# Top MLP run chunk by chunk inside the group pipeline on two shared PSUM banks, with some late outer-product quads moved to the Vector engine

A Trainium2 kernel in raw Bass, reviewed for correctness before it was run.

## The reference

~~~python
import numpy as np
import jax
import jax.numpy as jnp
def _softmax(x, axis=-1):
    return jax.nn.softmax(x, axis=axis)
def _gelu(x):
    return jax.nn.gelu(x, approximate=True)
def _silu(x):
    return jax.nn.silu(x)
def _sigmoid(x):
    return jax.nn.sigmoid(x)
def _layernorm(x, axis=-1, eps=1e-05):
    m = jnp.mean(x, axis=axis, keepdims=True)
    v = jnp.var(x, axis=axis, keepdims=True)
    return (x - m) / jnp.sqrt(v + eps)
def _scatter_add(tgt, idx, src, axis=0):
    return tgt.at[idx].add(src)
def _segment_sum(src, seg, n):
    return jax.ops.segment_sum(src, seg, n)
kernel_name = 'mk_dlrm_tower_d1_rec_r8_2b36f3'
def setup_inputs(seed: int=0):
    np.random.seed(seed)
    _w = jnp.asarray
    def _rec_inputs():
        import jax
        import jax.numpy as jnp
        _tk = jax.random.key(seed)
        dense_ctx = jax.random.normal(jax.random.fold_in(_tk, 190), (2048, 16), jnp.float32)
        ids = jnp.stack([jax.random.randint(jax.random.fold_in(_tk, 200 + f), (2048,), 0, v, jnp.int32) for f, v in enumerate([1250, 12500, 1000, 12500, 1250, 1250, 12500, 12500, 1000, 12500, 1250, 12500, 1250, 12500, 1000, 1000])], axis=1)
        tbl_0 = 0.05 * jax.random.normal(jax.random.fold_in(_tk, 500 + 0), (1250, 256), jnp.float32)
        tbl_1 = 0.05 * jax.random.normal(jax.random.fold_in(_tk, 500 + 1), (12500, 256), jnp.float32)
        tbl_2 = 0.05 * jax.random.normal(jax.random.fold_in(_tk, 500 + 2), (1000, 256), jnp.float32)
        tbl_3 = 0.05 * jax.random.normal(jax.random.fold_in(_tk, 500 + 3), (12500, 256), jnp.float32)
        tbl_4 = 0.05 * jax.random.normal(jax.random.fold_in(_tk, 500 + 4), (1250, 256), jnp.float32)
        tbl_5 = 0.05 * jax.random.normal(jax.random.fold_in(_tk, 500 + 5), (1250, 256), jnp.float32)
        tbl_6 = 0.05 * jax.random.normal(jax.random.fold_in(_tk, 500 + 6), (12500, 256), jnp.float32)
        tbl_7 = 0.05 * jax.random.normal(jax.random.fold_in(_tk, 500 + 7), (12500, 256), jnp.float32)
        tbl_8 = 0.05 * jax.random.normal(jax.random.fold_in(_tk, 500 + 8), (1000, 256), jnp.float32)
        tbl_9 = 0.05 * jax.random.normal(jax.random.fold_in(_tk, 500 + 9), (12500, 256), jnp.float32)
        tbl_10 = 0.05 * jax.random.normal(jax.random.fold_in(_tk, 500 + 10), (1250, 256), jnp.float32)
        tbl_11 = 0.05 * jax.random.normal(jax.random.fold_in(_tk, 500 + 11), (12500, 256), jnp.float32)
        tbl_12 = 0.05 * jax.random.normal(jax.random.fold_in(_tk, 500 + 12), (1250, 256), jnp.float32)
        tbl_13 = 0.05 * jax.random.normal(jax.random.fold_in(_tk, 500 + 13), (12500, 256), jnp.float32)
        tbl_14 = 0.05 * jax.random.normal(jax.random.fold_in(_tk, 500 + 14), (1000, 256), jnp.float32)
        tbl_15 = 0.05 * jax.random.normal(jax.random.fold_in(_tk, 500 + 15), (1000, 256), jnp.float32)
        _rk = jax.random.fold_in(_tk, 7)
        W_top1 = 0.125 * jax.random.normal(jax.random.fold_in(_tk, 801), (64, 512), jnp.float32)
        W_top2 = 0.0441942 * jax.random.normal(jax.random.fold_in(_tk, 802), (512, 256), jnp.float32)
        W_top3 = 0.0625 * jax.random.normal(jax.random.fold_in(_tk, 803), (256, 1), jnp.float32)
        b_top1 = jnp.zeros((512,), jnp.float32)
        b_top2 = jnp.zeros((256,), jnp.float32)
        return (dense_ctx, ids, tbl_0, tbl_1, tbl_2, tbl_3, tbl_4, tbl_5, tbl_6, tbl_7, tbl_8, tbl_9, tbl_10, tbl_11, tbl_12, tbl_13, tbl_14, tbl_15, W_top1, b_top1, W_top2, b_top2, W_top3)
    dense_ctx, ids, tbl_0, tbl_1, tbl_2, tbl_3, tbl_4, tbl_5, tbl_6, tbl_7, tbl_8, tbl_9, tbl_10, tbl_11, tbl_12, tbl_13, tbl_14, tbl_15, W_top1, b_top1, W_top2, b_top2, W_top3 = _rec_inputs()
    def _L0_rec_setup():
        import jax, jax.numpy as jnp
        import numpy as np
        B, F, E = (512, 16, 256)
        N_LAYERS = 3
        key = jax.random.key(seed)
        k1, k2, k3 = jax.random.split(key, 3)
        x = jax.random.normal(k1, (B, F, E), dtype=jnp.float32)
        Ws = jax.random.normal(k2, (N_LAYERS, F, F * F), dtype=jnp.float32) * 0.05
        bs = jax.random.normal(k3, (N_LAYERS, F), dtype=jnp.float32) * 0.05
        return {'x': x, 'Ws': Ws, 'bs': bs}
    _L0_rec_all = _L0_rec_setup()
    _L0_rec_in = {k: v for k, v in _L0_rec_all.items() if k in ('Ws', 'bs')}
    del _L0_rec_all
    return {'dense_ctx': dense_ctx, 'ids': ids, 'tbl_0': tbl_0, 'tbl_1': tbl_1, 'tbl_2': tbl_2, 'tbl_3': tbl_3, 'tbl_4': tbl_4, 'tbl_5': tbl_5, 'tbl_6': tbl_6, 'tbl_7': tbl_7, 'tbl_8': tbl_8, 'tbl_9': tbl_9, 'tbl_10': tbl_10, 'tbl_11': tbl_11, 'tbl_12': tbl_12, 'tbl_13': tbl_13, 'tbl_14': tbl_14, 'tbl_15': tbl_15, 'W_top1': W_top1, 'b_top1': b_top1, 'W_top2': W_top2, 'b_top2': b_top2, 'W_top3': W_top3, 'L0_rec_Ws': _L0_rec_in['Ws'], 'L0_rec_bs': _L0_rec_in['bs']}
def reference(dense_ctx, ids, tbl_0, tbl_1, tbl_2, tbl_3, tbl_4, tbl_5, tbl_6, tbl_7, tbl_8, tbl_9, tbl_10, tbl_11, tbl_12, tbl_13, tbl_14, tbl_15, W_top1, b_top1, W_top2, b_top2, W_top3, L0_rec_Ws, L0_rec_bs):
    import jax
    import jax.numpy as jnp
    def _L0_rec_ref(x, Ws, bs):
        import jax, jax.numpy as jnp
        import numpy as np
        B, F, E = (512, 16, 256)
        N_LAYERS = 3
        B_, F_, E_ = x.shape
        n_layers = Ws.shape[0]
        xk = x
        outs = []
        for i in range(n_layers):
            z = jnp.einsum('bfe,bge->bfge', x, xk).reshape(B_, F_ * F_, E_)
            z = jnp.swapaxes(z, 1, 2)
            z = jnp.einsum('bcl,oc->bol', z, Ws[i]) + bs[i][None, :, None]
            z = jax.nn.relu(z)
            z = jnp.sum(z, axis=-1)
            outs.append(z)
            xk = jnp.broadcast_to(z[:, :, None], (B_, F_, E_))
        return jnp.concatenate(outs, axis=1)
    e = jnp.stack([tbl_0[ids[:, 0]], tbl_1[ids[:, 1]], tbl_2[ids[:, 2]], tbl_3[ids[:, 3]], tbl_4[ids[:, 4]], tbl_5[ids[:, 5]], tbl_6[ids[:, 6]], tbl_7[ids[:, 7]], tbl_8[ids[:, 8]], tbl_9[ids[:, 9]], tbl_10[ids[:, 10]], tbl_11[ids[:, 11]], tbl_12[ids[:, 12]], tbl_13[ids[:, 13]], tbl_14[ids[:, 14]], tbl_15[ids[:, 15]]], axis=1)
    z = _L0_rec_ref(e, L0_rec_Ws, L0_rec_bs)
    z = z.reshape(z.shape[0], -1)
    h = jnp.concatenate([z, dense_ctx], axis=1)
    h = jnp.maximum(h @ W_top1 + b_top1, 0.0)
    h = jnp.maximum(h @ W_top2 + b_top2, 0.0)
    y = h @ W_top3
    return y
_drawn_inputs = setup_inputs
def setup_inputs(seed=0):
    import zlib
    import numpy as np
    out = dict(_drawn_inputs(seed))
    spreads = {'b_top1': (0.0, 2.0), 'b_top2': (0.0, 2.0)}
    factors = {'dense_ctx': 8.0}
    for name, (base, spread) in spreads.items():
        noise = np.random.default_rng([zlib.crc32(name.encode()), seed]).standard_normal(out[name].shape)
        drawn = base * np.exp(spread * noise) if base else spread * noise
        out[name] = jnp.asarray(drawn.astype(out[name].dtype))
    for name, factor in factors.items():
        out[name] = (out[name] * factor).astype(out[name].dtype)
    return out
~~~

## The kernel before

This version passed the check below.

~~~python
from contextlib import ExitStack
import numpy as np
import concourse.bass as bass
from concourse import mybir
FP32 = mybir.dt.float32
INT32 = mybir.dt.int32
UINT32 = mybir.dt.uint32
ALU = mybir.AluOpType
ACT = mybir.ActivationFunctionType
AX = mybir.AxisListType
VOCABS = [1250, 12500, 1000, 12500, 1250, 1250, 12500, 12500, 1000, 12500, 1250, 12500, 1250, 12500, 1000, 1000]
P = 128
BATCH = 2048
F = 16
E = 256
LAYERS = 3
EC = E // P
ROWS = P // F
TILES = BATCH // ROWS
QUAD = 4
QUADS = TILES // QUAD
GROUP = 16
SLOTS = GROUP // QUAD
GROUPS = TILES // GROUP
BLOCKS = QUAD * EC * ROWS
WRAP = F + F // 2
SHIFTS = F // 2
PAIRS = SHIFTS * F + F // 2
PAIR_TILES = 2
HALVES = QUAD // PAIR_TILES
LAG1 = SLOTS + 3
LAG2 = 3 * SLOTS + 1
DENSE = 16
HID1, HID2 = 512, 256
CHUNK = 512
CHUNKS = BATCH // CHUNK
CHUNK_TILES = TILES // CHUNKS
H1 = HID1 // P
H2 = HID2 // P
PER_TILE = EC * ROWS
DVE_BLOCKS = (BLOCKS, BLOCKS, BLOCKS, BLOCKS - PER_TILE // 2)
POOL_SLOTS = [j for j in range(SLOTS) if DVE_BLOCKS[j] < BLOCKS]
RELUS0 = QUAD + 1
def at_least(eng, sem, value):
    if not isinstance(value, int) or value > 0:
        eng.wait_ge(sem, value)
def exists(n, count):
    return not isinstance(n, int) or 0 <= n < count
def build(nc, tables, ids_t, id_top, id_base, w_cols, biases, ident, block_ones, own_field,
          unpack_sel, dense_t, w_top1, b_top1, w_top2, b_top2, w_top3, y_out):
    ctx = ExitStack()
    with ctx:
        def sb(name, shape, dt=FP32):
            return ctx.enter_context(nc.sbuf_tensor(name, shape, dt))
        def ps(name, shape):
            return ctx.enter_context(nc.psum_tensor(name, shape, FP32))
        def sem(name):
            return ctx.enter_context(nc.semaphore(name))
        emb = sb("emb", [P, SLOTS, QUAD * E])
        emb_t = sb("emb_t", [P, SLOTS, BLOCKS * WRAP])
        prods = sb("prods", [P, 2, QUAD, EC * ROWS * PAIRS])
        relu0 = sb("relu0", [P, QUAD, PAIRS - F])
        own0 = sb("own0", [P, GROUP, F])
        own_sum0 = sb("own_sum0", [P, GROUP])
        proj = sb("proj", [P, TILES, 2, F])
        outer = sb("outer", [P, 2, 2, QUAD, F * F])
        z_all = sb("z_all", [P, LAYERS, TILES])
        z_diag = sb("z_diag", [P, 2, GROUP * F])
        z_rep = sb("z_rep", [P, 2, GROUP * F])
        ids_sb = sb("ids_sb", [P, TILES], INT32)
        rows_sb = sb("rows_sb", [P, TILES], INT32)
        rows_now = sb("rows_now", [P, GROUP], UINT32)
        id_lim = sb("id_lim", [P, 2], INT32)
        id_lim_f = sb("id_lim_f", [P, 2])
        w_sb = sb("w_sb", [P, LAYERS, EC, 2, 2 * F])
        bias_sb = sb("bias_sb", [P, LAYERS])
        ident_sb = sb("ident_sb", [P, P])
        ones_sb = sb("ones_sb", [P, P])
        own_sb = sb("own_sb", [P, F])
        unpack_sb = sb("unpack_sb", [P, LAYERS, ROWS, LAYERS * F])
        h0 = sb("h0", [LAYERS * F + DENSE, BATCH])
        w1_sb = sb("w1_sb", [LAYERS * F + DENSE, HID1])
        b1_sb = sb("b1_sb", [P, H1])
        w2_sb = sb("w2_sb", [P, H1, HID2])
        b2_sb = sb("b2_sb", [P, H2])
        w3_sb = sb("w3_sb", [P, H2])
        y_sb = sb("y_sb", [1, 2, CHUNK])
        h1 = sb("h1", [P, H1, CHUNK])
        h2 = sb("h2", [P, H2, CHUNK])
        turn_ps = ps("turn_ps", [P, 2, QUAD * E])
        sum_ps = ps("sum_ps", [P, HALVES, 512])
        proj_ps = ps("proj_ps", [P, 512])
        rep_ps = ps("rep_ps", [P, 512])
        ids_in = sem("ids_in")
        consts_in = sem("consts_in")
        top_in = sem("top_in")
        dve_setup = sem("dve_setup")
        rows_ready = sem("rows_ready")
        rows_copied = sem("rows_copied")
        gathered = [sem(f"gathered{j}") for j in range(SLOTS)]
        turned = sem("turned")
        emb_t_ready = sem("emb_t_ready")
        prods_dve = sem("prods_dve")
        squares_ready = sem("squares_ready")
        prods_pool = sem("prods_pool")
        sums_done = sem("sums_done")
        relu0_ready = sem("relu0_ready")
        own_sum_ready = sem("own_sum_ready")
        proj_done = sem("proj_done")
        proj_ready = sem("proj_ready")
        z0_ready = sem("z0_ready")
        z_ready = [None, sem("z_ready1"), sem("z_ready2")]
        diag_ready = [sem(f"diag_ready{k}") for k in range(2)]
        rep_done = [sem(f"rep_done{k}") for k in range(2)]
        rep_ready = [sem(f"rep_ready{k}") for k in range(2)]
        outer_ready = [sem(f"outer_ready{k}") for k in range(2)]
        unpacked = sem("unpacked")
        h0_ready = sem("h0_ready")
        h1_done = sem("h1_done")
        h1_ready = sem("h1_ready")
        h2_done = sem("h2_done")
        h2_ready = sem("h2_ready")
        y_done = sem("y_done")
        y_ready = sem("y_ready")
        y_stored = sem("y_stored")
        N_CONSTS = 6
        N_TOP = 6
        LAST = GROUPS + 4
        def made(g, j):
            return 2 * (g * SLOTS + j + 1)
        def made_pool(g, j):
            return 2 * (g * len(POOL_SLOTS) + len([s for s in POOL_SLOTS if s <= j]))
        def before(g, j, by):
            return g + (j - by) // SLOTS, (j - by) % SLOTS
        def multiply(eng, j, b0, b1, own, done):
            x = emb_t[:, j, :].rearrange("p (n w) -> p n w", w=WRAP)[:, b0:b1, :]
            out = prods[:, j % 2, :, :].rearrange("p t (n k) -> p (t n) k", k=PAIRS)[:, b0:b1, :]
            step = [list(d) for d in x.ap]
            shifted = bass.AP(x.tensor, x.offset + 1, [step[0], step[1], [1, SHIFTS - 1], [1, F]])
            same = own[:, b0:b1, :]
            every = same[:, :, 0:F].rearrange("p n (u f) -> p n u f", u=1).broadcast_to([P, b1 - b0, SHIFTS - 1, F])
            eng.tensor_tensor(out[:, :, F:SHIFTS * F].rearrange("p n (s f) -> p n s f", f=F), every, shifted,
                              ALU.mult).then_inc(done, 1)
            eng.tensor_tensor(out[:, :, SHIFTS * F:], same[:, :, 0:F // 2], x[:, :, F // 2:F], ALU.mult).then_inc(done, 1)
        def quad_waits(eng, g, j):
            eng.wait_ge(emb_t_ready, 2 * (g * SLOTS + j + 1))
            at_least(eng, sums_done, HALVES * (g * SLOTS + j - 1))
        def outer_products(eng, k, g, j):
            if exists(g, GROUPS):
                q = g * SLOTS + j
                eng.wait_ge(rep_ready[k], g + 1)
                at_least(eng, z_ready[k + 1], QUAD * (q - 1))
                y = proj[:, bass.ds(q * QUAD, QUAD), k, :]
                y = y.rearrange("p t (f u) -> p t f u", u=1).broadcast_to([P, QUAD, F, F])
                z = z_rep[:, k, j * QUAD * F:(j + 1) * QUAD * F].rearrange("p (t u f) -> p t u f", u=1, f=F)
                z = z.broadcast_to([P, QUAD, F, F])
                out = outer[:, k, j % 2, :, :].rearrange("p t (f g) -> p t f g", g=F)
                eng.tensor_tensor(out, y, z, ALU.mult).then_inc(outer_ready[k], 1)
        def spread(eng, k, g):
            if exists(g, GROUPS):
                if k == 0:
                    eng.wait_ge(z0_ready, g + 1)
                else:
                    eng.wait_ge(z_ready[1], (g + 1) * GROUP)
                at_least(eng, rep_ready[k], g)
                z = z_all[:, k, bass.ds(g * GROUP, GROUP)].rearrange("p (t u) -> p t u", u=1).broadcast_to([P, GROUP, F])
                m = own_sb[:].rearrange("p (u f) -> p u f", u=1).broadcast_to([P, GROUP, F])
                eng.tensor_tensor(z_diag[:, k, :].rearrange("p (t f) -> p t f", f=F), z, m, ALU.mult).then_inc(diag_ready[k], 1)
        block = ctx.enter_context(nc.Block())
        @block.sync
        def _(sp):
            sp.dma_start(ids_sb[:], ids_t).then_inc(ids_in, 16)
            sp.dma_start(id_lim[:, 0:1], id_top).then_inc(ids_in, 16)
            sp.dma_start(id_lim[:, 1:2], id_base).then_inc(ids_in, 16)
            sp.dma_start(ident_sb[:], ident).then_inc(consts_in, 16)
            sp.dma_start(w_sb[:], w_cols).then_inc(consts_in, 16)
            sp.dma_start(bias_sb[:], biases).then_inc(consts_in, 16)
            sp.dma_start(ones_sb[:], block_ones).then_inc(consts_in, 16)
            sp.dma_start(own_sb[:], own_field).then_inc(consts_in, 16)
            sp.dma_start(unpack_sb[:], unpack_sel).then_inc(consts_in, 16)
            sp.dma_start(h0[LAYERS * F:, :], dense_t).then_inc(top_in, 16)
            sp.dma_start(w1_sb[:], w_top1).then_inc(top_in, 16)
            sp.dma_start(b1_sb[:], b_top1).then_inc(top_in, 16)
            sp.dma_start(w2_sb[:], w_top2).then_inc(top_in, 16)
            sp.dma_start(b2_sb[:], b_top2).then_inc(top_in, 16)
            sp.dma_start(w3_sb[:], w_top3).then_inc(top_in, 16)
            for c in range(CHUNKS):
                sp.wait_ge(y_ready, c + 1)
                sp.dma_start(y_out[:, c * CHUNK:(c + 1) * CHUNK], y_sb[:, c % 2, :]).then_inc(y_stored, 16)
                sp.wait_ge(y_stored, 16 * (c + 1))
        @block.gpsimd
        def _(pool):
            pool.wait_ge(rows_ready, 1)
            def take_rows(g, j):
                if exists(g, GROUPS):
                    q = g * SLOTS + j
                    at_least(pool, turned, q - SLOTS + 1)
                    at_least(pool, gathered[j], g * QUAD * 16)
                    nc.gpsimd.tensor_copy(rows_now[:, j * QUAD:(j + 1) * QUAD],
                                          rows_sb[:, bass.ds(q * QUAD, QUAD)].bitcast(UINT32)).then_inc(rows_copied, 1)
            def rows_taken(g, j):
                if exists(g, GROUPS):
                    pool.wait_ge(rows_copied, g * SLOTS + j + 1)
            def gather(g, j):
                if exists(g, GROUPS):
                    for i in range(QUAD):
                        nc.gpsimd.indirect_dma_start(
                            out=emb[:, j, i * E:(i + 1) * E], out_offset=None, in_=tables,
                            in_offset=bass.IndirectOffsetOnAxis(ap=rows_now[:, j * QUAD + i:j * QUAD + i + 1], axis=0),
                        ).then_inc(gathered[j], 16)
            def products(g, j):
                if exists(g, GROUPS) and j in POOL_SLOTS:
                    quad_waits(pool, g, j)
                    multiply(nc.gpsimd, j, DVE_BLOCKS[j], BLOCKS, emb_t[:, j, :].rearrange("p (n w) -> p n w", w=WRAP), prods_pool)
            def step(g):
                for j in range(SLOTS):
                    take_rows(g + 1, j)
                    rows_taken(g + 1, j)
                    g1, j1 = before(g, j, -1)
                    products(g1, j1)
                    outer_products(nc.gpsimd, 1, *before(g, j, LAG2))
                    gather(g + 1, j)
                    outer_products(nc.gpsimd, 0, *before(g, j, LAG1))
            for j in range(SLOTS):
                take_rows(0, j)
            rows_taken(0, SLOTS - 1)
            for j in range(SLOTS):
                gather(0, j)
            pool.wait_ge(consts_in, N_CONSTS * 16)
            products(0, 0)
            for g in range(4):
                step(g)
            with pool.Fori(4, GROUPS - 1) as g:
                step(g)
            for g in range(GROUPS - 1, LAST):
                step(g)
        @block.vector
        def _(dve):
            dve.wait_ge(ids_in, 3 * 16)
            nc.vector.tensor_copy(id_lim_f[:], id_lim[:]).then_inc(dve_setup, 1)
            dve.wait_ge(dve_setup, 1)
            nc.vector.tensor_scalar(rows_sb[:], ids_sb[:], 0.0, id_lim_f[:, 0:1], ALU.max, ALU.min).then_inc(dve_setup, 1)
            dve.wait_ge(dve_setup, 2)
            nc.vector.tensor_scalar(rows_sb[:], rows_sb[:], id_lim_f[:, 1:2], None, ALU.add).then_inc(rows_ready, 1)
            dve.wait_ge(consts_in, N_CONSTS * 16)
            def finish0(g):
                if exists(g, GROUPS):
                    dve.wait_ge(relu0_ready, RELUS0 * SLOTS * (g + 1))
                    nc.vector.tensor_reduce(own_sum0[:], own0[:], AX.X, ALU.add).then_inc(own_sum_ready, 1)
                    dve.wait_ge(own_sum_ready, g + 1)
                    z = z_all[:, 0, bass.ds(g * GROUP, GROUP)]
                    nc.vector.scalar_tensor_tensor(out=z, in0=z, scalar=2.0, in1=own_sum0[:],
                                                   op0=ALU.mult, op1=ALU.add).then_inc(z0_ready, 1)
            def products(g, j):
                if exists(g, GROUPS):
                    quad_waits(dve, g, j)
                    multiply(nc.vector, j, 0, DVE_BLOCKS[j], turn_ps[:, j % 2, :].rearrange("p (n f) -> p n f", f=F), prods_dve)
            def step(g):
                for j in range(SLOTS):
                    products(*before(g, j, -1))
                    if j == 0:
                        spread(nc.vector, 1, g - 3)
                        finish0(g - 1)
                    if j == 1:
                        spread(nc.vector, 0, g - 1)
            products(0, 0)
            for g in range(4):
                step(g)
            with dve.Fori(4, GROUPS - 1) as g:
                step(g)
            for g in range(GROUPS - 1, LAST):
                step(g)
        @block.scalar
        def _(act):
            act.wait_ge(consts_in, N_CONSTS * 16)
            def take_turned(g, j):
                if exists(g, GROUPS):
                    q = g * SLOTS + j
                    act.wait_ge(turned, q + 1)
                    at_least(act, prods_dve, made(g - 1, j))
                    if j in POOL_SLOTS:
                        at_least(act, prods_pool, made_pool(g - 1, j))
                    at_least(act, proj_done, g)
                    src = turn_ps[:, j % 2, :].rearrange("p (n f) -> p n f", f=F)
                    out = emb_t[:, j, :].rearrange("p (n w) -> p n w", w=WRAP)
                    nc.scalar.copy(out[:, :, 0:F], src).then_inc(emb_t_ready, 1)
                    nc.scalar.copy(out[:, :, F:WRAP], src[:, :, 0:F // 2]).then_inc(emb_t_ready, 1)
            def squares(g, j):
                if exists(g, GROUPS):
                    q = g * SLOTS + j
                    act.wait_ge(emb_t_ready, 2 * (q + 1))
                    at_least(act, sums_done, HALVES * (q - 1))
                    out = prods[:, j % 2, :, :].rearrange("p t (n k) -> p (t n) k", k=PAIRS)[:, :, 0:F]
                    nc.scalar.square(out, emb_t[:, j, :].rearrange("p (n w) -> p n w", w=WRAP)[:, :, 0:F]).then_inc(squares_ready, 1)
            def take_proj(g):
                if exists(g, GROUPS):
                    act.wait_ge(proj_done, g + 1)
                    nc.scalar.copy(proj[:, bass.ds(g * GROUP, GROUP), :, :],
                                   proj_ps[:].rearrange("p (k t f) -> p t k f", k=2, f=F)).then_inc(proj_ready, 1)
            def relu_pairs(g, j):
                if exists(g, GROUPS):
                    q = g * SLOTS + j
                    for i in range(QUAD):
                        h, t = i // PAIR_TILES, i % PAIR_TILES
                        act.wait_ge(sums_done, HALVES * q + h + 1)
                        nc.scalar.activation(relu0[:, i, :], sum_ps[:, h, t * PAIRS + F:(t + 1) * PAIRS], ACT.Relu,
                                             bias=bias_sb[:, 0:1], accum_out=z_all[:, 0, bass.ds(q * QUAD + i, 1)]).then_inc(relu0_ready, 1)
                    at_least(act, own_sum_ready, g)
                    own = sum_ps[:, :, 0:PAIR_TILES * PAIRS].rearrange("p h (t k) -> p h t k", k=PAIRS)[:, :, :, 0:F]
                    nc.scalar.activation(own0[:, j * QUAD:(j + 1) * QUAD, :].rearrange("p (h t) f -> p h t f", h=HALVES), own,
                                         ACT.Relu, bias=bias_sb[:, 0:1]).then_inc(relu0_ready, 1)
            def relu_outer(k, g, j):
                if exists(g, GROUPS):
                    q = g * SLOTS + j
                    act.wait_ge(outer_ready[k], q + 1)
                    for i in range(QUAD):
                        x = outer[:, k, j % 2, i, :]
                        nc.scalar.activation(x, x, ACT.Relu, bias=bias_sb[:, k + 1:k + 2],
                                             accum_out=z_all[:, k + 1, bass.ds(q * QUAD + i, 1)]).then_inc(z_ready[k + 1], 1)
            def take_rep(k, g):
                if exists(g, GROUPS):
                    act.wait_ge(rep_done[k], g + 1)
                    at_least(act, outer_ready[k], g * SLOTS)
                    nc.scalar.copy(z_rep[:, k, :], rep_ps[:, 0:GROUP * F]).then_inc(rep_ready[k], 1)
            def step(g):
                for j in range(SLOTS):
                    relu_pairs(*before(g, j, 1))
                    take_turned(*before(g, j, -2))
                    squares(*before(g, j, -1))
                    if j == 3:
                        take_rep(0, g - 1)
                    if j == 1:
                        take_rep(1, g - 3)
                    relu_outer(0, *before(g, j, LAG1 + 1))
                    relu_outer(1, *before(g, j, LAG2 + 1))
                    if j == 2:
                        take_proj(g)
            take_turned(0, 0)
            take_turned(0, 1)
            squares(0, 0)
            for g in range(4):
                step(g)
            with act.Fori(4, GROUPS - 1) as g:
                step(g)
            for g in range(GROUPS - 1, LAST):
                step(g)
            act.wait_ge(top_in, N_TOP * 16)
            for c in range(CHUNKS):
                act.wait_ge(unpacked, c + 1)
                nc.scalar.copy(h0[0:LAYERS * F, c * CHUNK:(c + 1) * CHUNK], rep_ps[0:LAYERS * F, :]).then_inc(h0_ready, 1)
                for i in range(H1):
                    act.wait_ge(h1_done, c * H1 + i + 1)
                    if c > 0:
                        act.wait_ge(h2_done, c * H2)
                    nc.scalar.activation(h1[:, i, :], turn_ps[:, i // 2, i % 2 * 512:(i % 2 + 1) * 512], ACT.Relu,
                                         bias=b1_sb[:, i:i + 1]).then_inc(h1_ready, 1)
                for i in range(H2):
                    act.wait_ge(h2_done, c * H2 + i + 1)
                    if c > 0:
                        act.wait_ge(y_done, c)
                    nc.scalar.activation(h2[:, i, :], sum_ps[:, i, :], ACT.Relu, bias=b2_sb[:, i:i + 1]).then_inc(h2_ready, 1)
                act.wait_ge(y_done, c + 1)
                if c >= 2:
                    act.wait_ge(y_stored, 16 * (c - 1))
                nc.scalar.copy(y_sb[:, c % 2, :], proj_ps[0:1, :]).then_inc(y_ready, 1)
        @block.tensor
        def _(pe):
            pe.wait_ge(consts_in, N_CONSTS * 16)
            def turn(g, j):
                if exists(g, GROUPS):
                    q = g * SLOTS + j
                    pe.wait_ge(gathered[j], (g + 1) * QUAD * 16)
                    at_least(pe, emb_t_ready, 2 * (q - 1))
                    at_least(pe, prods_dve, made(*before(g, j, 2)))
                    for i in range(QUAD * EC):
                        last = nc.tensor.transpose(turn_ps[:, j % 2, i * P:(i + 1) * P], emb[:, j, i * P:(i + 1) * P], ident_sb[:])
                    last.then_inc(turned, 1)
            def sum_pairs(g, j):
                if exists(g, GROUPS):
                    q = g * SLOTS + j
                    pe.wait_ge(squares_ready, q + 1)
                    pe.wait_ge(prods_dve, made(g, j))
                    if j in POOL_SLOTS:
                        pe.wait_ge(prods_pool, made_pool(g, j))
                    for h in range(HALVES):
                        at_least(pe, relu0_ready, RELUS0 * q)
                        x = prods[:, j % 2, h * PAIR_TILES:(h + 1) * PAIR_TILES, :]
                        x = x.rearrange("p t (c r k) -> p c r t k", c=EC, r=ROWS)
                        for c in range(EC):
                            for odd in range(2):
                                for s in range(ROWS // 2):
                                    last = nc.tensor.matmul(
                                        sum_ps[s * 2 * F:(s + 1) * 2 * F, h, 0:PAIR_TILES * PAIRS], w_sb[:, 0, c, odd, :],
                                        x[:, c, 2 * s + odd, :, :], start=c == 0 and odd == 0, stop=c == EC - 1 and odd == 1)
                        last.then_inc(sums_done, 1)
            def project(g):
                if exists(g, GROUPS):
                    pe.wait_ge(emb_t_ready, 2 * SLOTS * (g + 1))
                    at_least(pe, proj_ready, g)
                    x = emb_t[:].rearrange("p q (t c r w) -> p c r (q t) w", t=QUAD, c=EC, r=ROWS)
                    for k in range(2):
                        for c in range(EC):
                            for odd in range(2):
                                for s in range(ROWS // 2):
                                    last = nc.tensor.matmul(
                                        proj_ps[s * 2 * F:(s + 1) * 2 * F, k * GROUP * F:(k + 1) * GROUP * F],
                                        w_sb[:, k + 1, c, odd, :], x[:, c, 2 * s + odd, :, 0:F],
                                        start=c == 0 and odd == 0, stop=c == EC - 1 and odd == 1)
                    last.then_inc(proj_done, 1)
            def repeat_z(k, g):
                if exists(g, GROUPS):
                    pe.wait_ge(diag_ready[k], g + 1)
                    if k == 0:
                        at_least(pe, rep_ready[1], g - 1)
                    else:
                        pe.wait_ge(rep_ready[0], min(g + 2, GROUPS) if isinstance(g, int) else g + 2)
                    nc.tensor.matmul(rep_ps[:, 0:GROUP * F], ones_sb[:], z_diag[:, k, :], start=True, stop=True).then_inc(rep_done[k], 1)
            def step(g):
                for j in range(SLOTS):
                    turn(*before(g, j, -2))
                    if j == 1:
                        repeat_z(1, g - 3)
                    if j == 2:
                        repeat_z(0, g - 1)
                    sum_pairs(g, j)
                    if j == 1:
                        project(g)
            turn(0, 0)
            turn(0, 1)
            for g in range(4):
                step(g)
            with pe.Fori(4, GROUPS - 1) as g:
                step(g)
            for g in range(GROUPS - 1, LAST):
                step(g)
            pe.wait_ge(top_in, N_TOP * 16)
            pe.wait_ge(z_ready[2], TILES)
            pe.wait_ge(rep_ready[1], GROUPS)
            for c in range(CHUNKS):
                if c > 0:
                    pe.wait_ge(h0_ready, c)
                for r in range(ROWS):
                    for k in range(LAYERS):
                        last = nc.tensor.matmul(rep_ps[0:LAYERS * F, r * CHUNK_TILES:(r + 1) * CHUNK_TILES], unpack_sb[:, k, r, :],
                                                z_all[:, k, c * CHUNK_TILES:(c + 1) * CHUNK_TILES], start=k == 0, stop=k == LAYERS - 1)
                last.then_inc(unpacked, 1)
                pe.wait_ge(h0_ready, c + 1)
                for i in range(H1):
                    if c > 0:
                        pe.wait_ge(h1_ready, (c - 1) * H1 + i + 1)
                    nc.tensor.matmul(turn_ps[:, i // 2, i % 2 * 512:(i % 2 + 1) * 512], w1_sb[:, i * P:(i + 1) * P],
                                     h0[:, c * CHUNK:(c + 1) * CHUNK], start=True, stop=True).then_inc(h1_done, 1)
                for i in range(H2):
                    if c > 0:
                        pe.wait_ge(h2_ready, (c - 1) * H2 + i + 1)
                    for a in range(H1):
                        pe.wait_ge(h1_ready, c * H1 + a + 1)
                        last = nc.tensor.matmul(sum_ps[:, i, :], w2_sb[:, a, i * P:(i + 1) * P], h1[:, a, :],
                                                start=a == 0, stop=a == H1 - 1)
                    last.then_inc(h2_done, 1)
                if c > 0:
                    pe.wait_ge(y_ready, c)
                for i in range(H2):
                    pe.wait_ge(h2_ready, c * H2 + i + 1)
                    last = nc.tensor.matmul(proj_ps[0:1, :], w3_sb[:, i:i + 1], h2[:, i, :], start=i == 0, stop=i == H2 - 1)
                last.then_inc(y_done, 1)
def shape_constants():
    row_of = np.arange(P) // F
    unpack = np.zeros((ROWS, F, LAYERS, ROWS, LAYERS, F), np.float32)
    for r in range(ROWS):
        for k in range(LAYERS):
            unpack[r, range(F), k, r, k, range(F)] = 1.0
    return dict(
        id_top=np.tile(np.array(VOCABS, np.int32) - 1, ROWS).reshape(P, 1),
        id_base=np.tile(np.cumsum([0] + VOCABS[:-1]).astype(np.int32), ROWS).reshape(P, 1),
        ident=np.eye(P, dtype=np.float32), block_ones=(row_of[:, None] == row_of[None, :]).astype(np.float32),
        own_field=np.tile(np.eye(F, dtype=np.float32), (ROWS, 1)),
        unpack_sel=unpack.reshape(P, LAYERS, ROWS, LAYERS * F))
def kernel(**inputs):
    import concourse.bacc as bacc
    from concourse.bass_utils import run_bass_kernel_spmd
    x = {name: np.asarray(a) for name, a in inputs.items()}
    ids = x["ids"].reshape(ROWS, TILES, F).transpose(0, 2, 1).reshape(P, TILES)
    w = x["L0_rec_Ws"].reshape(LAYERS, F, EC, P).transpose(3, 0, 2, 1)
    w_cols = np.zeros((P, LAYERS, EC, 2, 2 * F), w.dtype)
    w_cols[:, :, :, 0, :F] = w
    w_cols[:, :, :, 1, F:] = w
    dense = x["dense_ctx"].reshape(ROWS, CHUNKS, CHUNK_TILES, DENSE).transpose(3, 1, 0, 2).reshape(DENSE, BATCH)
    const = shape_constants()
    arrays = {
        "tables": np.concatenate([x[f"tbl_{i}"] for i in range(F)], axis=0),
        "ids_t": ids, "id_top": const["id_top"], "id_base": const["id_base"],
        "w_cols": w_cols, "biases": np.tile(x["L0_rec_bs"].T, (ROWS, 1)),
        "ident": const["ident"], "block_ones": const["block_ones"], "own_field": const["own_field"],
        "unpack_sel": const["unpack_sel"], "dense_t": dense,
        "w_top1": x["W_top1"], "b_top1": x["b_top1"].reshape(H1, P).T,
        "w_top2": x["W_top2"].reshape(H1, P, HID2).transpose(1, 0, 2), "b_top2": x["b_top2"].reshape(H2, P).T,
        "w_top3": x["W_top3"].reshape(H2, P).T,
    }
    arrays = {name: np.ascontiguousarray(a) for name, a in arrays.items()}
    nc = bacc.Bacc("TRN2", target_bir_lowering=False, num_devices=1)
    args = [nc.dram_tensor(name, a.shape, mybir.dt.from_np(a.dtype), kind="ExternalInput").ap() for name, a in arrays.items()]
    y = nc.dram_tensor("y", (1, BATCH), FP32, kind="ExternalOutput").ap()
    build(nc, *args, y)
    r = run_bass_kernel_spmd(nc, [arrays], core_ids=[0])
    got = r.results[0]["y"].reshape(CHUNKS, ROWS, CHUNK_TILES)
    return got.transpose(1, 0, 2).reshape(BATCH, 1)
~~~

## The change

The top network no longer waits for all 256 tiles. Each 512-row chunk runs as soon as its four groups have all three layer outputs, using `rep_ps` and `proj_ps` in turn between pipeline steps. In the tail, where the Vector engine has no pair products left, it takes seven late quads from GpSimd and ScalarE, doing the outer product, bias with ReLU, and sum itself in spent `prods` space. One pair of counters, `top_done` and `top_read`, replaces the seven separate semaphores of the old top network.

~~~diff
--- before.py
+++ after.py
@@ -40,8 +40,15 @@
 PER_TILE = EC * ROWS
 DVE_BLOCKS = (BLOCKS, BLOCKS, BLOCKS, BLOCKS - PER_TILE // 2)
 POOL_SLOTS = [j for j in range(SLOTS) if DVE_BLOCKS[j] < BLOCKS]
 RELUS0 = QUAD + 1
+VECTOR_QUADS = ((59, 62), (52, 54, 57, 59, 62))
+TOP_USES = 2 + H1 + H2
+CHUNK_GROUPS = GROUPS // CHUNKS
+def others(k, q):
+    return q - len([v for v in VECTOR_QUADS[k] if v < q]) if isinstance(q, int) else q
+def on_vector(k, q):
+    return isinstance(q, int) and q in VECTOR_QUADS[k]
 def at_least(eng, sem, value):
     if not isinstance(value, int) or value > 0:
         eng.wait_ge(sem, value)
 def exists(n, count):
@@ -113,15 +120,13 @@
         diag_ready = [sem(f"diag_ready{k}") for k in range(2)]
         rep_done = [sem(f"rep_done{k}") for k in range(2)]
         rep_ready = [sem(f"rep_ready{k}") for k in range(2)]
         outer_ready = [sem(f"outer_ready{k}") for k in range(2)]
-        unpacked = sem("unpacked")
-        h0_ready = sem("h0_ready")
-        h1_done = sem("h1_done")
-        h1_ready = sem("h1_ready")
-        h2_done = sem("h2_done")
-        h2_ready = sem("h2_ready")
-        y_done = sem("y_done")
+        outer_vector = [sem(f"outer_vector{k}") for k in range(2)]
+        relu_vector = [sem(f"relu_vector{k}") for k in range(2)]
+        z_vector = [sem(f"z_vector{k}") for k in range(2)]
+        top_done = sem("top_done")
+        top_read = sem("top_read")
         y_ready = sem("y_ready")
         y_stored = sem("y_stored")
         N_CONSTS = 6
         N_TOP = 6
@@ -144,25 +149,23 @@
             eng.tensor_tensor(out[:, :, SHIFTS * F:], same[:, :, 0:F // 2], x[:, :, F // 2:F], ALU.mult).then_inc(done, 1)
         def quad_waits(eng, g, j):
             eng.wait_ge(emb_t_ready, 2 * (g * SLOTS + j + 1))
             at_least(eng, sums_done, HALVES * (g * SLOTS + j - 1))
-        def outer_products(eng, k, g, j):
-            if exists(g, GROUPS):
-                q = g * SLOTS + j
-                eng.wait_ge(rep_ready[k], g + 1)
-                at_least(eng, z_ready[k + 1], QUAD * (q - 1))
-                y = proj[:, bass.ds(q * QUAD, QUAD), k, :]
-                y = y.rearrange("p t (f u) -> p t f u", u=1).broadcast_to([P, QUAD, F, F])
-                z = z_rep[:, k, j * QUAD * F:(j + 1) * QUAD * F].rearrange("p (t u f) -> p t u f", u=1, f=F)
-                z = z.broadcast_to([P, QUAD, F, F])
-                out = outer[:, k, j % 2, :, :].rearrange("p t (f g) -> p t f g", g=F)
-                eng.tensor_tensor(out, y, z, ALU.mult).then_inc(outer_ready[k], 1)
+        def outer_product(eng, k, g, j, out, done):
+            q = g * SLOTS + j
+            y = proj[:, bass.ds(q * QUAD, QUAD), k, :]
+            y = y.rearrange("p t (f u) -> p t f u", u=1).broadcast_to([P, QUAD, F, F])
+            z = z_rep[:, k, j * QUAD * F:(j + 1) * QUAD * F].rearrange("p (t u f) -> p t u f", u=1, f=F)
+            z = z.broadcast_to([P, QUAD, F, F])
+            eng.tensor_tensor(out.rearrange("p t (f g) -> p t f g", g=F), y, z, ALU.mult).then_inc(done, 1)
         def spread(eng, k, g):
             if exists(g, GROUPS):
                 if k == 0:
                     eng.wait_ge(z0_ready, g + 1)
                 else:
-                    eng.wait_ge(z_ready[1], (g + 1) * GROUP)
+                    eng.wait_ge(z_ready[1], others(0, (g + 1) * SLOTS) * QUAD)
+                    if isinstance(g, int):
+                        at_least(eng, z_vector[0], (g + 1) * SLOTS - others(0, (g + 1) * SLOTS))
                 at_least(eng, rep_ready[k], g)
                 z = z_all[:, k, bass.ds(g * GROUP, GROUP)].rearrange("p (t u) -> p t u", u=1).broadcast_to([P, GROUP, F])
                 m = own_sb[:].rearrange("p (u f) -> p u f", u=1).broadcast_to([P, GROUP, F])
                 eng.tensor_tensor(z_diag[:, k, :].rearrange("p (t f) -> p t f", f=F), z, m, ALU.mult).then_inc(diag_ready[k], 1)
@@ -211,17 +214,23 @@
             def products(g, j):
                 if exists(g, GROUPS) and j in POOL_SLOTS:
                     quad_waits(pool, g, j)
                     multiply(nc.gpsimd, j, DVE_BLOCKS[j], BLOCKS, emb_t[:, j, :].rearrange("p (n w) -> p n w", w=WRAP), prods_pool)
+            def outer_products(k, g, j):
+                if exists(g, GROUPS) and not on_vector(k, g * SLOTS + j):
+                    n = others(k, g * SLOTS + j)
+                    pool.wait_ge(rep_ready[k], g + 1)
+                    at_least(pool, z_ready[k + 1], QUAD * (n - 1))
+                    outer_product(nc.gpsimd, k, g, j, outer[:, k, (n if isinstance(n, int) else j) % 2, :, :], outer_ready[k])
             def step(g):
                 for j in range(SLOTS):
                     take_rows(g + 1, j)
                     rows_taken(g + 1, j)
                     g1, j1 = before(g, j, -1)
                     products(g1, j1)
-                    outer_products(nc.gpsimd, 1, *before(g, j, LAG2))
+                    outer_products(1, *before(g, j, LAG2))
                     gather(g + 1, j)
-                    outer_products(nc.gpsimd, 0, *before(g, j, LAG1))
+                    outer_products(0, *before(g, j, LAG1))
             for j in range(SLOTS):
                 take_rows(0, j)
             rows_taken(0, SLOTS - 1)
             for j in range(SLOTS):
@@ -254,16 +263,31 @@
             def products(g, j):
                 if exists(g, GROUPS):
                     quad_waits(dve, g, j)
                     multiply(nc.vector, j, 0, DVE_BLOCKS[j], turn_ps[:, j % 2, :].rearrange("p (n f) -> p n f", f=F), prods_dve)
+            def whole_quad(k, g, j):
+                if on_vector(k, g * SLOTS + j):
+                    q = g * SLOTS + j
+                    n = VECTOR_QUADS[k].index(q) + 1
+                    x = prods[:, 0, 0, 0:QUAD * F * F].rearrange("p (t n) -> p t n", t=QUAD)
+                    dve.wait_ge(sums_done, HALVES * SLOTS * GROUPS)
+                    dve.wait_ge(rep_ready[k], g + 1)
+                    outer_product(nc.vector, k, g, j, x, outer_vector[k])
+                    dve.wait_ge(outer_vector[k], n)
+                    nc.vector.tensor_scalar(x, x, bias_sb[:, k + 1:k + 2], 0.0, ALU.add, ALU.max).then_inc(relu_vector[k], 1)
+                    dve.wait_ge(relu_vector[k], n)
+                    nc.vector.tensor_reduce(z_all[:, k + 1, q * QUAD:(q + 1) * QUAD], x, AX.X, ALU.add).then_inc(z_vector[k], 1)
             def step(g):
                 for j in range(SLOTS):
                     products(*before(g, j, -1))
                     if j == 0:
                         spread(nc.vector, 1, g - 3)
                         finish0(g - 1)
                     if j == 1:
                         spread(nc.vector, 0, g - 1)
+                    if isinstance(g, int):
+                        whole_quad(0, *before(g, j, LAG1))
+                        whole_quad(1, *before(g, j, LAG2))
             products(0, 0)
             for g in range(4):
                 step(g)
             with dve.Fori(4, GROUPS - 1) as g:
@@ -309,21 +333,24 @@
                     own = sum_ps[:, :, 0:PAIR_TILES * PAIRS].rearrange("p h (t k) -> p h t k", k=PAIRS)[:, :, :, 0:F]
                     nc.scalar.activation(own0[:, j * QUAD:(j + 1) * QUAD, :].rearrange("p (h t) f -> p h t f", h=HALVES), own,
                                          ACT.Relu, bias=bias_sb[:, 0:1]).then_inc(relu0_ready, 1)
             def relu_outer(k, g, j):
-                if exists(g, GROUPS):
-                    q = g * SLOTS + j
-                    act.wait_ge(outer_ready[k], q + 1)
+                if exists(g, GROUPS) and not on_vector(k, g * SLOTS + j):
+                    q = g * SLOTS + j
+                    n = others(k, q)
+                    act.wait_ge(outer_ready[k], n + 1)
                     for i in range(QUAD):
-                        x = outer[:, k, j % 2, i, :]
+                        x = outer[:, k, (n if isinstance(n, int) else j) % 2, i, :]
                         nc.scalar.activation(x, x, ACT.Relu, bias=bias_sb[:, k + 1:k + 2],
                                              accum_out=z_all[:, k + 1, bass.ds(q * QUAD + i, 1)]).then_inc(z_ready[k + 1], 1)
             def take_rep(k, g):
                 if exists(g, GROUPS):
                     act.wait_ge(rep_done[k], g + 1)
-                    at_least(act, outer_ready[k], g * SLOTS)
+                    at_least(act, outer_ready[k], others(k, g * SLOTS))
+                    if isinstance(g, int):
+                        at_least(act, outer_vector[k], g * SLOTS - others(k, g * SLOTS))
                     nc.scalar.copy(z_rep[:, k, :], rep_ps[:, 0:GROUP * F]).then_inc(rep_ready[k], 1)
-            def step(g):
+            def step(g, top=None):
                 for j in range(SLOTS):
                     relu_pairs(*before(g, j, 1))
                     take_turned(*before(g, j, -2))
                     squares(*before(g, j, -1))
@@ -334,36 +361,43 @@
                     relu_outer(0, *before(g, j, LAG1 + 1))
                     relu_outer(1, *before(g, j, LAG2 + 1))
                     if j == 2:
                         take_proj(g)
+                    if j == 0 and top is not None:
+                        top_output(top)
+            def top_bank(c, n):
+                act.wait_ge(top_done, c * TOP_USES + n + 1)
+                return rep_ps if n % 2 == 0 else proj_ps
+            def top_hidden(c):
+                act.wait_ge(top_in, N_TOP * 16)
+                nc.scalar.copy(h0[0:LAYERS * F, c * CHUNK:(c + 1) * CHUNK], top_bank(c, 0)[0:LAYERS * F, :]).then_inc(top_read, 1)
+                for i in range(H1):
+                    nc.scalar.activation(h1[:, i, :], top_bank(c, 1 + i)[:], ACT.Relu, bias=b1_sb[:, i:i + 1]).then_inc(top_read, 1)
+            def top_output(c):
+                for i in range(H2):
+                    nc.scalar.activation(h2[:, i, :], top_bank(c, 1 + H1 + i)[:], ACT.Relu, bias=b2_sb[:, i:i + 1]).then_inc(top_read, 1)
+                if c >= 2:
+                    act.wait_ge(y_stored, 16 * (c - 1))
+                nc.scalar.copy(y_sb[:, c % 2, :], top_bank(c, TOP_USES - 1)[0:1, :]).then_inc(top_read, 1)
+                act.wait_ge(top_read, (c + 1) * TOP_USES)
+                act.sem_inc(y_ready, 1)
             take_turned(0, 0)
             take_turned(0, 1)
             squares(0, 0)
             for g in range(4):
                 step(g)
-            with act.Fori(4, GROUPS - 1) as g:
-                step(g)
-            for g in range(GROUPS - 1, LAST):
-                step(g)
-            act.wait_ge(top_in, N_TOP * 16)
-            for c in range(CHUNKS):
-                act.wait_ge(unpacked, c + 1)
-                nc.scalar.copy(h0[0:LAYERS * F, c * CHUNK:(c + 1) * CHUNK], rep_ps[0:LAYERS * F, :]).then_inc(h0_ready, 1)
-                for i in range(H1):
-                    act.wait_ge(h1_done, c * H1 + i + 1)
-                    if c > 0:
-                        act.wait_ge(h2_done, c * H2)
-                    nc.scalar.activation(h1[:, i, :], turn_ps[:, i // 2, i % 2 * 512:(i % 2 + 1) * 512], ACT.Relu,
-                                         bias=b1_sb[:, i:i + 1]).then_inc(h1_ready, 1)
-                for i in range(H2):
-                    act.wait_ge(h2_done, c * H2 + i + 1)
-                    if c > 0:
-                        act.wait_ge(y_done, c)
-                    nc.scalar.activation(h2[:, i, :], sum_ps[:, i, :], ACT.Relu, bias=b2_sb[:, i:i + 1]).then_inc(h2_ready, 1)
-                act.wait_ge(y_done, c + 1)
-                if c >= 2:
-                    act.wait_ge(y_stored, 16 * (c - 1))
-                nc.scalar.copy(y_sb[:, c % 2, :], proj_ps[0:1, :]).then_inc(y_ready, 1)
+            for c in range(CHUNKS - 1):
+                last = CHUNK_GROUPS * c + 7
+                with act.Fori(4 if c == 0 else last - 2, min(last + 1, GROUPS - 1)) as g:
+                    step(g)
+                if last == GROUPS - 1:
+                    step(last)
+                top_hidden(c)
+                step(last + 1, c)
+            for g in range(GROUPS + 1, LAST):
+                step(g)
+            top_hidden(CHUNKS - 1)
+            top_output(CHUNKS - 1)
         @block.tensor
         def _(pe):
             pe.wait_ge(consts_in, N_CONSTS * 16)
             def turn(g, j):
@@ -414,57 +448,73 @@
                         at_least(pe, rep_ready[1], g - 1)
                     else:
                         pe.wait_ge(rep_ready[0], min(g + 2, GROUPS) if isinstance(g, int) else g + 2)
                     nc.tensor.matmul(rep_ps[:, 0:GROUP * F], ones_sb[:], z_diag[:, k, :], start=True, stop=True).then_inc(rep_done[k], 1)
-            def step(g):
+            def step(g, top=None):
                 for j in range(SLOTS):
                     turn(*before(g, j, -2))
                     if j == 1:
+                        if top is not None:
+                            pe.wait_ge(top_read, (top + 1) * TOP_USES)
                         repeat_z(1, g - 3)
                     if j == 2:
                         repeat_z(0, g - 1)
                     sum_pairs(g, j)
                     if j == 1:
                         project(g)
+                    if j == 0 and top is not None:
+                        top_output(top)
+            def top_bank(c, n):
+                if n >= 2:
+                    pe.wait_ge(top_read, c * TOP_USES + n - 1)
+                return rep_ps if n % 2 == 0 else proj_ps
+            def top_hidden(c):
+                pe.wait_ge(top_in, N_TOP * 16)
+                pe.wait_ge(z_ready[2], others(1, (c + 1) * CHUNK_GROUPS * SLOTS) * QUAD)
+                at_least(pe, z_vector[1], (c + 1) * CHUNK_GROUPS * SLOTS - others(1, (c + 1) * CHUNK_GROUPS * SLOTS))
+                if c < CHUNKS - 1:
+                    pe.wait_ge(rep_ready[0], CHUNK_GROUPS * c + 7)
+                    pe.wait_ge(proj_ready, CHUNK_GROUPS * c + 8)
+                else:
+                    pe.wait_ge(rep_ready[1], GROUPS)
+                out = top_bank(c, 0)
+                for r in range(ROWS):
+                    for k in range(LAYERS):
+                        last = nc.tensor.matmul(out[0:LAYERS * F, r * CHUNK_TILES:(r + 1) * CHUNK_TILES], unpack_sb[:, k, r, :],
+                                                z_all[:, k, c * CHUNK_TILES:(c + 1) * CHUNK_TILES], start=k == 0, stop=k == LAYERS - 1)
+                last.then_inc(top_done, 1)
+                pe.wait_ge(top_read, c * TOP_USES + 1)
+                for i in range(H1):
+                    nc.tensor.matmul(top_bank(c, 1 + i)[:], w1_sb[:, i * P:(i + 1) * P],
+                                     h0[:, c * CHUNK:(c + 1) * CHUNK], start=True, stop=True).then_inc(top_done, 1)
+            def top_output(c):
+                for i in range(H2):
+                    out = top_bank(c, 1 + H1 + i)
+                    for a in range(H1):
+                        pe.wait_ge(top_read, c * TOP_USES + 2 + a)
+                        last = nc.tensor.matmul(out[:], w2_sb[:, a, i * P:(i + 1) * P], h1[:, a, :], start=a == 0, stop=a == H1 - 1)
+                    last.then_inc(top_done, 1)
+                out = top_bank(c, TOP_USES - 1)
+                for i in range(H2):
+                    pe.wait_ge(top_read, c * TOP_USES + 2 + H1 + i)
+                    last = nc.tensor.matmul(out[0:1, :], w3_sb[:, i:i + 1], h2[:, i, :], start=i == 0, stop=i == H2 - 1)
+                last.then_inc(top_done, 1)
             turn(0, 0)
             turn(0, 1)
             for g in range(4):
                 step(g)
-            with pe.Fori(4, GROUPS - 1) as g:
-                step(g)
-            for g in range(GROUPS - 1, LAST):
-                step(g)
-            pe.wait_ge(top_in, N_TOP * 16)
-            pe.wait_ge(z_ready[2], TILES)
-            pe.wait_ge(rep_ready[1], GROUPS)
-            for c in range(CHUNKS):
-                if c > 0:
-                    pe.wait_ge(h0_ready, c)
-                for r in range(ROWS):
-                    for k in range(LAYERS):
-                        last = nc.tensor.matmul(rep_ps[0:LAYERS * F, r * CHUNK_TILES:(r + 1) * CHUNK_TILES], unpack_sb[:, k, r, :],
-                                                z_all[:, k, c * CHUNK_TILES:(c + 1) * CHUNK_TILES], start=k == 0, stop=k == LAYERS - 1)
-                last.then_inc(unpacked, 1)
-                pe.wait_ge(h0_ready, c + 1)
-                for i in range(H1):
-                    if c > 0:
-                        pe.wait_ge(h1_ready, (c - 1) * H1 + i + 1)
-                    nc.tensor.matmul(turn_ps[:, i // 2, i % 2 * 512:(i % 2 + 1) * 512], w1_sb[:, i * P:(i + 1) * P],
-                                     h0[:, c * CHUNK:(c + 1) * CHUNK], start=True, stop=True).then_inc(h1_done, 1)
-                for i in range(H2):
-                    if c > 0:
-                        pe.wait_ge(h2_ready, (c - 1) * H2 + i + 1)
-                    for a in range(H1):
-                        pe.wait_ge(h1_ready, c * H1 + a + 1)
-                        last = nc.tensor.matmul(sum_ps[:, i, :], w2_sb[:, a, i * P:(i + 1) * P], h1[:, a, :],
-                                                start=a == 0, stop=a == H1 - 1)
-                    last.then_inc(h2_done, 1)
-                if c > 0:
-                    pe.wait_ge(y_ready, c)
-                for i in range(H2):
-                    pe.wait_ge(h2_ready, c * H2 + i + 1)
-                    last = nc.tensor.matmul(proj_ps[0:1, :], w3_sb[:, i:i + 1], h2[:, i, :], start=i == 0, stop=i == H2 - 1)
-                last.then_inc(y_done, 1)
+            for c in range(CHUNKS - 1):
+                last = CHUNK_GROUPS * c + 7
+                with pe.Fori(4 if c == 0 else last - 2, min(last + 1, GROUPS - 1)) as g:
+                    step(g)
+                if last == GROUPS - 1:
+                    step(last)
+                top_hidden(c)
+                step(last + 1, c)
+            for g in range(GROUPS + 1, LAST):
+                step(g)
+            top_hidden(CHUNKS - 1)
+            top_output(CHUNKS - 1)
 def shape_constants():
     row_of = np.arange(P) // F
     unpack = np.zeros((ROWS, F, LAYERS, ROWS, LAYERS, F), np.float32)
     for r in range(ROWS):
~~~

## The check

The check is the build for the chip, then a run in the instruction-level simulator with its race detector on. The run must end, and the outputs must be finite and agree with the reference within bounds. The ways it can end:

A. it passes
B. a data race: two accesses to the same memory (SBUF, PSUM or DRAM) that nothing orders, a PSUM bank conflict among them
C. a semaphore race: a wait that different increments can meet, or an increment or clear that is not ordered with a wait and can change what the wait sees
D. deadlock or hang: instructions wait on each other for ever, whether the build finds the cycle, the simulator stops, or the run times out
E. NaN or inf turns up in an output or on the way
F. wrong values: finite, but they differ from the reference by more than the check allows
G. a read of memory that was never written or still holds another tile's data, or an access out of bounds
H. the build refuses the kernel: no space, an operand or instruction that the hardware rules do not allow, or a check of the builder such as low-precision accumulation
I. the chip stops the program with an error

## The review, before the run

**Loop cover.** ACT and PE run steps 0-3, a loop over 4-7, step 8, a loop over 9-11, step 12, a loop over 13-14, then steps 15, 16 and 17-19. That covers 0..19 once each, matching the untouched Vector and GpSimd loops. The highest dynamic GpSimd quads are 4·14+3-13=46 for k=1 and 52 for k=0, below the first moved quads 52 and 59. The symbolic branch of `others` is therefore exact, and `j % 2` equals `n % 2` there.

**Top counters.** PE increments `top_done` 1+4+2+1=8 times per chunk. ACT increments `top_read` 1+4+2+1=8 times, equal to `TOP_USES`. Bank reuse waits for `c * TOP_USES + n - 1`, which is exactly the read of use n-2. The `h1[:, a]` wait of 2+a and the `h2[:, i]` wait of 6+i match.

**rep_ps and proj_ps.**
- Before chunk 0, PE waits for `rep_ready[0]` ≥ 7 and `proj_ready` ≥ 8. These are the reads of the last `repeat_z(0,6)` and `project(7)` in step 7. Chunks 1 and 2 give 11/12 and 15/16.
- Step j=0 touches neither bank outside the top code. At j=1, `pe.wait_ge(top_read, (top + 1) * TOP_USES)` precedes both `repeat_z` and `project`.
- Chunk 3 waits for `rep_ready[1]` ≥ 16, and nothing follows it.

**z_all.** Chunk 0 needs 64 on `z_ready[2]`; quad 15 is reached at ACT step 7, j=1. Layers 0 and 1 are ordered through `spread`, `diag_ready` and PE. Chunk 3 needs (64-5)·4=236 plus `z_vector[1]` ≥ 5, and both totals are reached.

**Compressed outer slots.** GpSimd and ACT use the same n. The wait `QUAD * (n - 1)` is the release of n-2. Example: k=1, q=55 gives n=53 and waits for 208, which is quads 0..51. `z_rep` is protected: `take_rep(0,15)` needs 59 plus one vector product, and `take_rep(1,15)` needs 56 plus four.

**Tail deadlock.**
- The Vector engine does q=52 (k=1) at step 16, j=1. It needs `rep_ready[1]` ≥ 14, which ACT supplies at step 16, j=1, after chunk 2's output.
- That output depends only on PE and on the first y store.
- `take_rep(0,15)` at ACT step 16, j=3 needs quad 59 from Vector step 16, j=2, which needs `rep_ready[0]` ≥ 15.
- `spread(1,15)` at step 18 follows quad 62 at step 17. No cycle found.

**Scratch in prods.** 1024 of 2176 columns are used. `sums_done` ≥ 128 means PE has read every product, and PE had itself waited on all writers. The read-after-write pairs inside a quad are guarded by `outer_vector` and `relu_vector`.

**Least trusted place.** Consecutive `whole_quad` calls share the same x. The next `tensor_tensor` may overwrite x after the previous `tensor_reduce` with no wait on `z_vector`, for example quad 52 (k=1) then quad 59 (k=0). This is only write-after-read on one in-order engine. The Trainium skill (VectorE: DVE Perf Modes) warns of same-engine read-after-write without a semaphore, and every such pair here has one. The next write streams behind the earlier read, so the values are safe. The residual risk is a detector that demands a semaphore even here.

**y output.** ACT waits for its own `top_read` total before `act.sem_inc(y_ready, 1)`, so the store sees finished bytes. `y_sb` reuse waits for `y_stored` ≥ 16·(c-1). `sem_inc` is a call the old version did not use, a small build risk.

**Numerics and shapes.** Add bias, max 0, then a sum over 256 in fp32 equals the ACT ReLU with accumulation. The reduce shape [P,4,256] to [P,4] follows the pattern of `finish0`. `proj`, `bias_sb` and `z_rep` are written and ordered before the Vector reads. SBUF and PSUM allocations are unchanged: 4+2+1+1 banks.

A 75%, B 12%, C 2%, D 4%, E 1%, F 2%, G 1%, H 3%, I 0%

Forecast: A

## The result

The version failed with a data race.

~~~text
RaceCondition: Single-core race (core 0)
WRITE(prods) without proper synchronization with prior op READ(prods) which is DVE instruction #196, but this WRITE is only synchronized with DVE instructions through #195.
Prior Instruction I-1000 : DVE TensorReduce wait:S[relu_vector1]>=1 out=[dt.float32@z_all_set+720:[[768, 128], [1, 4]]] in=[dt.float32@prods_set:[[17408, 128], [256, 4], [1, 256]]] op=AluOpType.add axis=AxisListType.X  update:S[z_vector1]++1
Current Instruction I-1003 : DVE TensorTensor wait:S[rep_ready0]>=15 out=[dt.float32@prods_set:[[17408, 128], [1, 1024]]] in=[dt.float32@proj_set+7552:[[8192, 128], [32, 4], [1, 16], [0, 16]], dt.float32@z_rep_set+192:[[512, 128], [16, 4], [0, 16], [1, 16]]] op=AluOpType.mult  update:S[outer_vector0]++1
~~~

## The repair

A later version passed the same check. Against the failing version:

~~~diff
--- before.py
+++ after.py
@@ -126,7 +126,6 @@
         z_vector = [sem(f"z_vector{k}") for k in range(2)]
         top_done = sem("top_done")
         top_read = sem("top_read")
-        y_ready = sem("y_ready")
         y_stored = sem("y_stored")
         N_CONSTS = 6
         N_TOP = 6
@@ -188,7 +187,7 @@
             sp.dma_start(b2_sb[:], b_top2).then_inc(top_in, 16)
             sp.dma_start(w3_sb[:], w_top3).then_inc(top_in, 16)
             for c in range(CHUNKS):
-                sp.wait_ge(y_ready, c + 1)
+                sp.wait_ge(top_read, (c + 1) * TOP_USES)
                 sp.dma_start(y_out[:, c * CHUNK:(c + 1) * CHUNK], y_sb[:, c % 2, :]).then_inc(y_stored, 16)
                 sp.wait_ge(y_stored, 16 * (c + 1))
         @block.gpsimd
@@ -268,7 +267,7 @@
                 if on_vector(k, g * SLOTS + j):
                     q = g * SLOTS + j
                     n = VECTOR_QUADS[k].index(q) + 1
-                    x = prods[:, 0, 0, 0:QUAD * F * F].rearrange("p (t n) -> p t n", t=QUAD)
+                    x = prods[:, 0, 2 * k + n % 2, 0:QUAD * F * F].rearrange("p (t n) -> p t n", t=QUAD)
                     dve.wait_ge(sums_done, HALVES * SLOTS * GROUPS)
                     dve.wait_ge(rep_ready[k], g + 1)
                     outer_product(nc.vector, k, g, j, x, outer_vector[k])
@@ -378,8 +377,6 @@
                 if c >= 2:
                     act.wait_ge(y_stored, 16 * (c - 1))
                 nc.scalar.copy(y_sb[:, c % 2, :], top_bank(c, TOP_USES - 1)[0:1, :]).then_inc(top_read, 1)
-                act.wait_ge(top_read, (c + 1) * TOP_USES)
-                act.sem_inc(y_ready, 1)
             take_turned(0, 0)
             take_turned(0, 1)
             squares(0, 0)
~~~

## Which parts matter

Each of these was run through the same check:

- only the part of the repair at lines 191 to 191 (from `sp.wait_ge(y_ready, c + 1)`) of the failing version: failed with a data race, as before
- only the part of the repair at lines 271 to 271 (from `x = prods[:, 0, 0, 0:QUAD * F * F].rearrange("p (t n) -> p t n", t=QUA`) of the failing version: passed the check
- only the part of the repair at lines 381 to 382 (from `act.wait_ge(top_read, (c + 1) * TOP_USES)`) of the failing version: deadlocked ("DeadlockException: Deadlock detected! / simulate(): machine quiescent with 8 timeline(s) still parked — deadlock: /   core 0 I-1000: parked on DeviceAcquire { device: Engine { engine: DVE, component: WAIT_STAGE }, role: OTHER, parts: DeviceParts { mask: 65535, mode: 0 } }")

## Why

**The place.** Every Vector quad used the same scratch:

`x = prods[:, 0, 0, 0:QUAD * F * F].rearrange("p (t n) -> p t n", t=QUAD)`

One call writes `x` with the outer product, rewrites it in place with `tensor_scalar`, and reads it with `tensor_reduce`. Two waits cover the steps inside a call: `dve.wait_ge(outer_vector[k], n)` and `dve.wait_ge(relu_vector[k], n)`. The reduce increments `z_vector[k]`, and the next call does not wait for it before writing `x` again.

**The instructions.**
- `z_all_set+720`: layer 2 starts at 2·256 = 512, and 720 − 512 = 208 = 4·52. So the prior reduce is k=1, quad 52.
- `proj_set+7552`: 7552 / 32 = tile 236 = 4·59, in the k=0 half. `z_rep_set+192` is j=3, and `rep_ready0>=15` is g=14. So the current write is k=0, quad 59.
- `LAG2` = 13 puts quad 52 at position 65 (step 16, j=1). `LAG1` = 7 puts quad 59 at position 66 (step 16, j=2). The two calls are adjacent.

The reduce waits on `relu_vector1>=1`, so DVE knows its work is complete up to the `tensor_scalar`. That matches "through #195". The reduce is #196.

The second call waits on `sums_done` and `rep_ready[0]`. The first was met before any Vector quad. The second comes from `take_rep(0, 14)`, whose chain back to DVE ends at `spread(0, 14)` in step 15, before quad 52. Neither implies that #196 has finished reading. The checker does not accept DVE program order in its place.

By the same reading the later pairs 59→54, 54→62, 62→57, 57→59 and 59→62 are open too. The run printed only the first.

**What removes it.** The line

`x = prods[:, 0, 2 * k + n % 2, 0:QUAD * F * F]...`

passed the check alone. k=0 uses slots 1, 0; k=1 uses 3, 2, 3, 2, 3. Adjacent calls never share a slot.

Slots are still reused: quad 57 takes slot 3 after quad 52. Between them stand complete calls, the first being quad 59. Its wait on `outer_vector[0]` is met only when a DVE instruction later than #196 has completed. If the engine completes its instructions in order, that covers #196. The checker appears to count that way: its message says "through" an instruction number, and this version passed. Quads 59 and 62 of k=1 likewise have a whole call between them and the earlier user of their slot. So the order rests on a wait that was met, not on issue order alone. Each slot holds 2176 columns and 1024 are used.

**What has nothing to do with it.** Moving the `sp` wait to `top_read` alone left the race as before. With the `top_read` wait, the two `y_ready` lines in `top_output` are no longer needed; the three edits form a separate simplification.

Deleting those two lines alone leaves `sp.wait_ge(y_ready, c + 1)`, which precedes the first store, with no increment anywhere. ACT in step 16, j=0 runs `top_output(2)` and waits for `y_stored` ≥ 16. Its `take_rep(1, 13)` comes later, at j=1, and would give the 14th `rep_ready[1]`, which DVE's quad 52 awaits. So DVE waits for ACT, ACT for SP, and SP for an increment that no instruction makes. That chain is read from the code; the message prints only a parked DVE instruction.

A wait on the previous call's `z_vector` before the outer product should also close the race: not run.

## On a chip

Harm on a chip is not shown. The Trainium skill (VectorE: DVE Perf Modes) measures stale data for read-after-write between unwaited Vector instructions, but gives no measurement of a write overtaking an earlier read. It has an unheld next instruction starting before the drain ends without saying how early, so neither safety nor damage is settled.

## The review in hindsight

The review found the exact fault and then argued it away. It named the least trusted place, the missing `z_vector` wait and even the pair "quad 52 (k=1) then quad 59 (k=0)", which is the pair in the message. It then chose A with B at 12%.

The step that went wrong is "This is only write-after-read on one in-order engine", followed by "The next write streams behind the earlier read, so the values are safe." Two things were assumed there. One is that safe values nearly settle the question, although the check includes a race detector; the review did name "a detector that demands a semaphore even here" as the residual risk, but gave it little weight. The other is that issue order on one engine counts as order between a read and a later write. For data passed between unwaited Vector instructions, the skill page it cited measures only read-after-write and supports neither.

The code gave a hint. `finish0` reuses `own_sum0`, and there the DVE itself waits on `z0_ready` in `spread(nc.vector, 0, g - 1)` before the next reduce writes it. Listing the latest DVE instruction that the waits before each later call's outer product cover would have shown coverage ending one instruction short of the reduce, at the `tensor_scalar`.

The counter, bank and deadlock work drew no contradiction: with line 271 alone changed, the rest, `act.sem_inc` included, passed.

## What to carry to other kernels

When several calls on one engine share a scratch buffer, check the seam between calls as well as the steps inside one: the last reader must be covered by a completion wait or an explicit drain before the next writer. This race detector did not accept Vector-engine program order: it reported a write after a read on that engine where nothing had waited on the read or on a later instruction of the engine. Rotating among slots passed here, where at least one call with its own waits lay between two uses of a slot. With any rotation, check that some wait or explicit drain between the two uses covers the last reader of the earlier one.
